# A change to a kernel

A Trainium2 kernel in raw Bass. Each change is traced through the code before it is run; then its result is given, and at the end why.

## The reference

~~~python
import numpy as np
import jax
import jax.numpy as jnp
def _softmax(x, axis=-1):
    return jax.nn.softmax(x, axis=axis)
def _gelu(x):
    return jax.nn.gelu(x, approximate=True)
def _silu(x):
    return jax.nn.silu(x)
def _sigmoid(x):
    return jax.nn.sigmoid(x)
def _layernorm(x, axis=-1, eps=1e-05):
    m = jnp.mean(x, axis=axis, keepdims=True)
    v = jnp.var(x, axis=axis, keepdims=True)
    return (x - m) / jnp.sqrt(v + eps)
def _scatter_add(tgt, idx, src, axis=0):
    return tgt.at[idx].add(src)
def _segment_sum(src, seg, n):
    return jax.ops.segment_sum(src, seg, n)
kernel_name = 'mk_xattn_seq_d1_seqx_r2_e184a8'
def setup_inputs(seed: int=0):
    np.random.seed(seed)
    _w = jnp.asarray
    def _rec_inputs():
        import jax
        import jax.numpy as jnp
        _rk = jax.random.key(seed)
        x = -0.0001108 + 0.9999 * jax.random.normal(jax.random.fold_in(_rk, 1), (2, 2048, 640), jnp.float32)
        _lenS = 2048 - jax.random.randint(jax.random.fold_in(_rk, 7), (2,), 0, max(1, 2048 // 4) + 1, jnp.int32)
        _lenS2 = 154 - jax.random.randint(jax.random.fold_in(_rk, 8), (2,), 0, max(1, 154 // 4) + 1, jnp.int32)
        _ctx_2048P = jax.random.normal(jax.random.fold_in(_rk, 11), (2, 16, 1024), jnp.float32)
        _ctx_2048c = jax.random.dirichlet(jax.random.fold_in(_rk, 511), 0.3 * jnp.ones((16,), jnp.float32), (2, 154))
        _ctx_2048t = jnp.einsum('bsk,bkd->bsd', _ctx_2048c, _ctx_2048P)
        _ctx_2048t = _ctx_2048t * jax.lax.rsqrt(jnp.mean(jnp.square(_ctx_2048t)) + 1e-12) * 0.953939
        ctx_2048 = -0.000395056 + 1.00006 * (_ctx_2048t + 0.3 * jax.random.normal(jax.random.fold_in(_rk, 611), (2, 154, 1024), jnp.float32))
        return (x, ctx_2048)
    x, ctx_2048 = _rec_inputs()
    def _L0_xattn_setup():
        import jax, jax.numpy as jnp
        import numpy as np
        NUM_HEADS = 20
        TEXT_LEN = 77
        IP_SCALE = 1.0
        def _attend(q, k, v, sm_scale):
            scores = jnp.einsum('bhsd,bhld->bhsl', q, k) * sm_scale
            probs = jax.nn.softmax(scores, axis=-1)
            return jnp.einsum('bhsl,bhld->bhsd', probs, v)
        def _split_heads(x, h):
            b, s, c = x.shape
            return x.reshape(b, s, h, c // h).transpose(0, 2, 1, 3)
        def _merge_heads(x):
            b, h, s, d = x.shape
            return x.transpose(0, 2, 1, 3).reshape(b, s, h * d)
        key = jax.random.key(seed)
        ks = jax.random.split(key, 8)
        B, S, C, CC, L = (8, 2048, 640, 1024, TEXT_LEN + 4)
        sd_q = 1.0 / np.sqrt(C)
        sd_kv = 1.0 / np.sqrt(CC)
        return {'hidden_states': jax.random.normal(ks[0], (B, S, C), jnp.float32), 'encoder_hidden_states': jax.random.normal(ks[1], (B, L, CC), jnp.float32), 'Wq': jax.random.normal(ks[2], (C, C), jnp.float32) * sd_q, 'Wk': jax.random.normal(ks[3], (C, CC), jnp.float32) * sd_kv, 'Wv': jax.random.normal(ks[4], (C, CC), jnp.float32) * sd_kv, 'Wk_ip': jax.random.normal(ks[5], (C, CC), jnp.float32) * sd_kv, 'Wv_ip': jax.random.normal(ks[6], (C, CC), jnp.float32) * sd_kv, 'Wo': jax.random.normal(ks[7], (C, C), jnp.float32) * sd_q, 'bo': jnp.zeros((C,), jnp.float32)}
    _L0_xattn_all = _L0_xattn_setup()
    _L0_xattn_in = {k: v for k, v in _L0_xattn_all.items() if k in ('Wq', 'Wk', 'Wv', 'Wk_ip', 'Wv_ip', 'Wo', 'bo')}
    del _L0_xattn_all
    return {'x': x, 'ctx_2048': ctx_2048, 'L0_xattn_Wq': _L0_xattn_in['Wq'], 'L0_xattn_Wk': _L0_xattn_in['Wk'], 'L0_xattn_Wv': _L0_xattn_in['Wv'], 'L0_xattn_Wk_ip': _L0_xattn_in['Wk_ip'], 'L0_xattn_Wv_ip': _L0_xattn_in['Wv_ip'], 'L0_xattn_Wo': _L0_xattn_in['Wo'], 'L0_xattn_bo': _L0_xattn_in['bo']}
def reference(x, ctx_2048, L0_xattn_Wq, L0_xattn_Wk, L0_xattn_Wv, L0_xattn_Wk_ip, L0_xattn_Wv_ip, L0_xattn_Wo, L0_xattn_bo):
    import jax
    import jax.numpy as jnp
    def _L0_xattn_ref(hidden_states, encoder_hidden_states, Wq, Wk, Wv, Wk_ip, Wv_ip, Wo, bo):
        import jax, jax.numpy as jnp
        import numpy as np
        NUM_HEADS = 20
        TEXT_LEN = 77
        IP_SCALE = 1.0
        def _attend(q, k, v, sm_scale):
            scores = jnp.einsum('bhsd,bhld->bhsl', q, k) * sm_scale
            probs = jax.nn.softmax(scores, axis=-1)
            return jnp.einsum('bhsl,bhld->bhsd', probs, v)
        def _split_heads(x, h):
            b, s, c = x.shape
            return x.reshape(b, s, h, c // h).transpose(0, 2, 1, 3)
        def _merge_heads(x):
            b, h, s, d = x.shape
            return x.transpose(0, 2, 1, 3).reshape(b, s, h * d)
        residual = hidden_states
        B, S, C = hidden_states.shape
        H = NUM_HEADS
        D = C // H
        sm_scale = 1.0 / jnp.sqrt(jnp.asarray(D, hidden_states.dtype))
        text = encoder_hidden_states[:, :TEXT_LEN, :]
        ip = encoder_hidden_states[:, TEXT_LEN:, :]
        q = _split_heads(hidden_states @ Wq.T, H)
        k = _split_heads(text @ Wk.T, H)
        v = _split_heads(text @ Wv.T, H)
        out_text = _merge_heads(_attend(q, k, v, sm_scale))
        k_ip = _split_heads(ip @ Wk_ip.T, H)
        v_ip = _split_heads(ip @ Wv_ip.T, H)
        out_ip = _merge_heads(_attend(q, k_ip, v_ip, sm_scale))
        out = out_text + IP_SCALE * out_ip
        out = out @ Wo.T + bo
        return out + residual
    x = _L0_xattn_ref(x, ctx_2048, L0_xattn_Wq, L0_xattn_Wk, L0_xattn_Wv, L0_xattn_Wk_ip, L0_xattn_Wv_ip, L0_xattn_Wo, L0_xattn_bo)
    return x
_drawn_inputs = setup_inputs
def setup_inputs(seed=0):
    import zlib
    import numpy as np
    out = dict(_drawn_inputs(seed))
    spreads = {'L0_xattn_bo': (0.0, 0.1)}
    factors = {}
    for name, (base, spread) in spreads.items():
        noise = np.random.default_rng([zlib.crc32(name.encode()), seed]).standard_normal(out[name].shape)
        drawn = base * np.exp(spread * noise) if base else spread * noise
        out[name] = jnp.asarray(drawn.astype(out[name].dtype))
    for name, factor in factors.items():
        out[name] = (out[name] * factor).astype(out[name].dtype)
    return out
~~~

## The kernel

This version passes the check below. Parts that the changes do not touch are left out, as marked.

~~~python
from contextlib import ExitStack
import numpy as np
import concourse.bass as bass
from concourse import mybir
ACT = mybir.ActivationFunctionType
ALU = mybir.AluOpType
AXIS = mybir.AxisListType
F32 = mybir.dt.float32
F32R = mybir.dt.float32r
P = 128
BATCHES, SEQ, C, CTX_C = 2, 2048, 640, 1024
HEADS, KEYS, BRANCHES = 20, 77, 2
D = C // HEADS
SCALE = float(np.float32(1.0) / np.sqrt(np.float32(D)))
GROUP = P // D
GROUPS = C // P
CTX_CHUNKS = CTX_C // P
N = 256
SUB = N // P
TILES = BATCHES * SEQ // N
STEPS = TILES // BATCHES
UNITS = TILES * GROUPS
BLK = GROUP * KEYS
SHIFT_ROW = 3 * D
STACK = SHIFT_ROW + BRANCHES
MAXES = SUB * BRANCHES
# ... lines 27 to 33 stand in the diff
        carry, c = divmod(c, GROUPS * BATCHES)
        self.t, self.c = t + carry, c
        self.batch, self.g = divmod(c, GROUPS)
        self.slot = c % 2
        self.fixed = isinstance(self.t, int)
    def plus(self, k):
        return Unit(self.t, self.c + k)
    def tile_plus(self, k):
        return Unit(self.t, self.c - self.g + k * GROUPS)
    def number(self, scale=1, plus=0):
        return self.t * (GROUPS * BATCHES * scale) + (self.c * scale + plus)
    def tile(self, scale=1, plus=0):
        return self.t * (BATCHES * scale) + (self.batch * scale + plus)
    def uses_of_slot(self, scale=1):
        return self.t * (GROUPS * BATCHES // 2 * scale) + (self.c // 2 + 1) * scale
    def exists(self):
        return not self.fixed or 0 <= self.t < STEPS
# ... lines 51 to 53 left out
def build(nc, x_d, ctx_d, wq_d, wk_d, wv_d, wo_d, bo_d, out_d):
    with ExitStack() as stack:
        def sbuf(name, shape, dt=F32, scope=stack):
            return scope.enter_context(nc.sbuf_tensor(name, shape, dt))
        def psum(name):
            return stack.enter_context(nc.psum_tensor(name, [P, 512], F32))
# ... lines 60 to 67 stand in the diff
        v = sbuf("v", [P, BRANCHES, BATCHES, C])
        bo = sbuf("bo", [P, GROUPS])
        ident = sbuf("ident", [P, P])
        sum_first = sbuf("sum_first", [P, D])
        sum_one = sbuf("sum_one", [P, 2 * D])
        low_rows = sbuf("low_rows", [P, 1])
        spread = sbuf("spread", [P, BRANCHES * GROUPS, GROUP, D], F32R)
        x_raw = sbuf("x_raw", [P, GROUPS, N])
        x_hi = sbuf("x_hi", [P, BATCHES, GROUPS, N], F32R)
        x_lo = sbuf("x_lo", [P, BATCHES, GROUPS, N], F32R)
        q_hi = sbuf("q_hi", [P, 2, N], F32R)
# ... lines 79 to 90 stand in the diff
        attn_lo = sbuf("attn_lo", [P, GROUPS, N], F32R)
        inv = sbuf("inv", [P, N])
        inv_hi = sbuf("inv_hi", [P, N], F32R)
        inv_parts = sbuf("inv_parts", [P, N], F32R)
        q_ps = psum("q_ps")
        x_ps = psum("x_ps")
        a_ps = [psum("a_ps0"), psum("a_ps1")]
        b_ps = [psum("b_ps0"), psum("b_ps1")]
# ... lines 99 to 110 stand in the diff
        consts = sem("consts")
        low_rows_done = sem("low_rows_done")
        shift_done = sem("shift_done")
# ... lines 114 to 122 stand in the diff
        q_acc = sem("q_acc")
        q_hi_done = sem("q_hi_done")
        q_top_done = sem("q_top_done")
        q_low_done = sem("q_low_done")
        q_third = [sem(f"q_third{s}") for s in range(2)]
        a_ready, a_drained = sem("a_ready"), sem("a_drained")
# ... lines 129 to 131 left out
        pv_drained = sem("pv_drained")
        inv_done = sem("inv_done")
        x_ready, x_drained = sem("x_ready"), sem("x_drained")
        attn_done = sem("attn_done")
        attn_hi_done, attn_lo_done = sem("attn_hi_done"), sem("attn_lo_done")
        res_loaded = sem("res_loaded")
# ... lines 138 to 144 stand in the diff
            def pair(t):
                for c in range(GROUPS * BATCHES):
                    emit(Unit(t, c))
            pair(0)
            with emit.engine.Fori(1, STEPS - 1) as t:
                pair(t)
            pair(STEPS - 1)
            for c in range(TAIL):
# ... lines 153 to 173 stand in the diff
                    sp.dma_start(q_stack[SHIFT_ROW + br:SHIFT_ROW + br + 1, u.slot].bitcast(F32),
                                 max_rows[br * GROUP:(br + 1) * GROUP, u.slot, :].bitcast(F32)).then_inc(max_in[u.slot], DMA)
            def store(u, m):
                wait(sp, x_drained, u.tile(X_ITEMS, GROUPS + m + 1))
                sp.dma_start(out_d[u.t, u.batch, :, m, :], res[:, m, :]).then_inc(stored, DMA)
            def third_block(u):
                wait(sp, q_top_done, u.number(1, 1))
                sp.dma_start(q_stack[2 * D:3 * D, u.slot].bitcast(F32),
                             q_stack[0:D, u.slot].bitcast(F32)).then_inc(q_third[u.slot], DMA)
            def emit(u):
# ... lines 184 to 186 left out
                    if tile.exists():
                        store(tile, m)
                if u.exists() and u.plus(1).exists():
                    maxima(u.plus(1))
                if u.exists() and u.plus(2).exists():
                    third_block(u.plus(2))
# ... lines 193 to 199 stand in the diff
                    sp.dma_start(x_raw[:], x_d[ahead.t, ahead.batch]).then_inc(x_loaded, DMA)
            third_block(Unit(0, 0))
            maxima(Unit(0, 0))
            third_block(Unit(0, 1))
            emit.engine = sp
            stages(emit)
            sp.wait_ge(stored, TILES * GROUPS * DMA)
        @block.gpsimd
        def _(pool):
            nc.gpsimd.memset(ident[:], 0.0).then_inc(consts, 1)
            pool.wait_ge(consts, 1)
            nc.gpsimd.affine_select(out=ident[:], in_=ident[:], compare_op=ALU.not_equal, fill=1.0, base=0,
                                    pattern=[[-1, P]], channel_multiplier=1).then_inc(consts, 1)
            nc.gpsimd.memset(sum_one[:], 0.0).then_inc(consts, 1)
            nc.gpsimd.memset(sum_first[:], 1.0).then_inc(consts, 1)
            pool.wait_ge(consts, 4)
            nc.gpsimd.memset(sum_one[:, D - 1:2 * D:HALF], 1.0).then_inc(consts, 1)
            for c in (0, HALF):
                nc.gpsimd.memset(sum_first[:, c + 1:c + BRANCHES * GROUPS], 0.0).then_inc(consts, 1)
            nc.gpsimd.memset(k_diag[:, 1].bitcast(F32), 0.0).then_inc(zeroed, 1)
            nc.gpsimd.memset(spread[:].bitcast(F32), 0.0).then_inc(consts, 1)
            for step, row in enumerate((0, HALF)):
                pool.wait_ge(consts, 8 + step)
                nc.gpsimd.affine_select(out=spread[:], in_=spread[:], compare_op=ALU.not_equal, fill=1.0, base=-row,
                                        pattern=[[-1, BRANCHES * GROUPS], [-D, GROUP], [0, D]],
                                        channel_multiplier=1).then_inc(consts, 1)
            def split_x(u):
                wait(pool, x_hi_done, u.tile(1, 1))
                nc.gpsimd.tensor_tensor(x_lo[:, u.batch], x_raw[:], x_hi[:, u.batch].bitcast(F32),
                                        ALU.subtract).then_inc(x_lo_done, 1)
# ... lines 230 to 235 left out
            def attn_low(u):
                wait(pool, attn_hi_done, u.number(1, 1))
                nc.gpsimd.tensor_tensor(attn_lo[:, u.g, :], attn[:, u.g, :], attn_hi[:, u.g, :].bitcast(F32),
                                        ALU.subtract).then_inc(attn_lo_done, 1)
            def emit(u):
                before, ahead = u.tile_plus(-1), u.tile_plus(1)
                if u.g == 0 and u.exists() and ahead.exists() and not (u.fixed and u.number() == 0):
                    split_x(ahead)
# ... lines 244 to 246 left out
                                        (add_branches, 4), (attn_low, 3), (attn_low, 4)]}.get(u.g, []):
                        step(before.plus(g))
            split_x(Unit(0, 0))
            split_x(Unit(0, GROUPS))
            emit.engine = pool
# ... lines 252 to 262 stand in the diff
                wait(act, q_low_done, u.number(1, -1))
                nc.scalar.activation(q_hi[:, u.slot, :], q_ps[:, 0:N], ACT.Copy).then_inc(q_hi_done, 1)
            def q_top(u, heads):
                wait(act, b_ready, u.number(GROUP, -GROUP))
                wait(act, q_hi_done, u.number(1, 1))
                for j in heads:
                    done = nc.scalar.activation(q_stack[0:D, u.slot, j, :],
                                                q_hi[j * D:(j + 1) * D, u.slot, :].bitcast(F32), ACT.Copy)
                    if j == GROUP - 1:
                        done.then_inc(q_top_done, 1)
            def exp(u, j):
                wait(act, b_ready, u.number(GROUP, j + 1))
                if j == 0:
                    wait(act, pv_ready, u.number())
                nc.scalar.activation(probs[0:KEYS, j, :], b_ps[j % 2][0:KEYS, :], ACT.Exp).then_inc(b_drained, 1)
            def keep_pv(u):
                wait(act, pv_ready, u.number(1, 1))
                wait(act, x_drained, u.tile(X_ITEMS, u.g + 1 - X_ITEMS))
                nc.scalar.activation(pv_sb[:, u.g, :], pv_ps[:], ACT.Copy).then_inc(pv_drained, 1)
            def split_x(u):
                wait(act, x_loaded, u.tile(DMA, DMA))
                wait(act, q_acc, u.number(1, -GROUPS))
                nc.scalar.activation(x_hi[:, u.batch], x_raw[:], ACT.Copy).then_inc(x_hi_done, 1)
            def attn_high(u):
                wait(act, attn_done, u.number(1, 1))
                nc.scalar.activation(attn_hi[:, u.g, :], attn[:, u.g, :], ACT.Copy).then_inc(attn_hi_done, 1)
            def emit(u):
# ... lines 290 to 305 left out
                    attn_parts(3, 4)
                if u.exists() and nxt.exists():
                    q_high(nxt)
                    q_top(nxt, range(GROUP))
                if u.g == 1:
# ... lines 311 to 348 stand in the diff
        def _(dve):
# ... lines 350 to 358 stand in the diff
            dve.wait_ge(shift_done, 1)
            for br in range(BRANCHES):
# ... lines 361 to 366 stand in the diff
                for j in range(GROUP):
                    rows = slice(j * D, (j + 1) * D)
                    done = nc.vector.tensor_tensor(q_stack[D:2 * D, u.slot, j, :], q_ps[rows, 0:N],
                                                   q_hi[rows, u.slot, :].bitcast(F32), ALU.subtract)
                done.then_inc(q_low_done, 1)
            def max_piece(u, k):
                item = u.number(A_ITEMS, k)
                sub, br = divmod(k, BRANCHES)
                wait(dve, a_ready, u.number(A_ITEMS, k + 1))
                bank = a_ps[(u.c * A_ITEMS + k) % 2]
                nc.vector.tensor_reduce(row_max[:, u.slot, sub, br * GROUP:(br + 1) * GROUP],
                                        bank[:, 0:BLK].rearrange("p (j n) -> p j n", j=GROUP), AXIS.X,
                                        ALU.max).then_inc(a_drained, 1)
            def max_turned(u):
                wait(dve, a_ready, u.number(A_ITEMS, A_ITEMS))
                wait(dve, max_in[u.slot], u.uses_of_slot(BRANCHES * DMA) - BRANCHES * DMA)
                nc.vector.tensor_copy(max_rows[:, u.slot, :],
                                      a_ps[(u.c * A_ITEMS + MAXES) % 2][0:BRANCHES * GROUP, 0:N]).then_inc(a_drained, 1)
            def invert_sums(u):
                wait(dve, pv_ready, u.number(1, GROUPS))
                wait(dve, x_ready, u.tile(X_ITEMS, GROUPS - X_ITEMS))
                nc.vector.reciprocal(inv[:], sum_ps[:, 0:N]).then_inc(inv_done, 1)
# ... lines 389 to 393 left out
            def normalise(u):
                wait(dve, x_ready, u.tile(X_ITEMS, u.g + 1))
                wait(dve, pv_drained, u.number(1, 1))
                wait(dve, attn_done, u.number(1, -1))
                nc.vector.tensor_tensor(scaled[:, u.slot, :], x_ps[:], pv_sb[:, u.g, :],
                                        ALU.mult).then_inc(x_drained, 1)
            def finish(u, m):
                wait(dve, x_ready, u.tile(X_ITEMS, GROUPS + m + 1))
                if m == 0:
                    wait(dve, res_loaded, u.tile(DMA, DMA))
                nc.vector.scalar_tensor_tensor(out=res[:, m, :], in0=x_ps[:, 0:N], scalar=bo[:, m:m + 1],
                                               in1=res[:, m, :], op0=ALU.add, op1=ALU.add).then_inc(x_drained, 1)
            def emit(u):
# ... lines 407 to 410 left out
                def end(what, k):
# ... lines 412 to 417 left out
                if u.g == 2:
                    end(normalise, 4)
                turn(2)
                turn(3)
                turn(MAXES)
# ... lines 423 to 426 left out
                if u.g == 1:
                    end(normalise, 2)
                if u.exists() and u.plus(2).exists():
                    q_low(u.plus(2))
                if u.g == 0:
                    end(normalise, 0)
                if u.g == 1:
# ... lines 434 to 468 stand in the diff
            stages(emit)
        @block.tensor
        def _(pe):
            def three_pass(out, hi, lo, moving_hi, moving_lo):
                steps = [(w, m, k) for w, m in ((hi, moving_hi), (lo, moving_hi), (hi, moving_lo)) for k in range(GROUPS)]
                for n, (w, m, k) in enumerate(steps):
                    yield lambda w=w, m=m, k=k, n=n: nc.tensor.matmul(
                        out, w(k), m(k), start=(n == 0), stop=(n == len(steps) - 1), skip_group_check=True)
            def project_q(u):
                cols = slice(u.g * P, (u.g + 1) * P)
                steps = list(three_pass(q_ps[:, 0:N], lambda k: wq_hi[:, k, cols], lambda k: wq_lo[:, k, cols],
                                        lambda k: x_hi[:, u.batch, k, :], lambda k: x_lo[:, u.batch, k, :]))
                def first():
                    if u.g == 0:
                        wait(pe, x_lo_done, u.tile(1, 1))
                    wait(pe, q_low_done, u.number())
                    steps[0]()
                return [first, *steps[1:-1], lambda: steps[-1]().then_inc(q_acc, 1)]
            def max_scores(u, k):
                sub, br = divmod(k, BRANCHES)
                if k == 0:
                    wait(pe, q_hi_done, u.number(1, 1))
                wait(pe, a_drained, u.number(A_ITEMS, k - 1))
                nc.tensor.matmul(a_ps[(u.c * A_ITEMS + k) % 2][:, 0:BLK], q_hi[:, u.slot, sub * P:(sub + 1) * P],
                                 k_diag[:, br, u.g, u.batch].rearrange("p j n -> p (j n)"),
                                 start=True, stop=True).then_inc(a_ready, 1)
            def turn_maxima(u):
                wait(pe, a_drained, u.number(A_ITEMS, MAXES))
                for sub in range(SUB):
                    done = nc.tensor.transpose(
                        a_ps[(u.c * A_ITEMS + MAXES) % 2][0:BRANCHES * GROUP, sub * P:(sub + 1) * P],
                        row_max[:, u.slot, sub, :], ident[:])
                done.then_inc(a_ready, 1)
            def scores(u, j):
                if j == 0:
                    wait(pe, q_low_done, u.number(1, 1))
                    wait(pe, q_third[u.slot], u.uses_of_slot(DMA))
                    wait(pe, max_in[u.slot], u.uses_of_slot(BRANCHES * DMA))
                wait(pe, b_drained, u.number(GROUP, j - 1))
                for br in range(BRANCHES):
                    done = nc.tensor.matmul(b_ps[j % 2][0:KEYS, br * N:(br + 1) * N],
                                            k_stack[0:STACK, br, u.g * GROUP + j, u.batch, :],
                                            q_stack[0:STACK, u.slot, j, :], start=True, stop=True)
                done.then_inc(b_ready, 1)
            def sums_and_pv(u):
                wait(pe, b_drained, u.number(GROUP, GROUP))
                if u.g == 0:
                    wait(pe, inv_done, u.tile(INV_STEPS, 1 - INV_STEPS))
                wait(pe, pv_drained, u.number())
                for br in range(BRANCHES):
                    c = BRANCHES * u.g + br
                    first = c == 0
# ... lines 521 to 525 left out
                for br in range(BRANCHES):
                    for j in range(GROUP):
                        h = u.g * GROUP + j
                        done = nc.tensor.matmul(pv_ps[j * D:(j + 1) * D, br * N:(br + 1) * N],
                                                v[:, br, u.batch, h * D:(h + 1) * D],
                                                probs[:, j, br * N:(br + 1) * N], start=True, stop=True)
                done.then_inc(pv_ready, 1)
            def spread_inverse(u):
# ... lines 534 to 536 left out
                for br in range(BRANCHES):
                    sel = spread[:, BRANCHES * u.g + br].rearrange("p j d -> p (j d)")
                    done = nc.tensor.matmul(x_ps[:, br * N:(br + 1) * N], sel, inv_parts[:], start=True, stop=True)
                done.then_inc(x_ready, 1)
            def project_out(u, m):
                cols = slice(m * P, (m + 1) * P)
                steps = list(three_pass(x_ps[:, 0:N], lambda k: wo_hi[:, k, cols], lambda k: wo_lo[:, k, cols],
# ... lines 544 to 549 stand in the diff
                def first_low():
                    if m == 0:
                        wait(pe, attn_lo_done, u.number(1, GROUPS))
                    steps[2 * GROUPS]()
                return [first, *steps[1:2 * GROUPS], first_low, *steps[2 * GROUPS + 1:-1],
                        lambda: steps[-1]().then_inc(x_ready, 1)]
            def emit(u):
# ... lines 557 to 587 left out
                find_max(MAXES)
# ... lines 589 to 591 left out
                run(out)
                if u.exists():
                    sums_and_pv(u)
                if u.g == 0:
                    spread_to(0)
                if u.g == 1:
# ... lines 598 to 646 stand in the diff
def kernel(x, ctx_2048, L0_xattn_Wq, L0_xattn_Wk, L0_xattn_Wv, L0_xattn_Wk_ip, L0_xattn_Wv_ip, L0_xattn_Wo, L0_xattn_bo):
    import concourse.bacc as bacc
# ... lines 649 to 655 stand in the diff
        "x_in": np.ascontiguousarray(x.reshape(BATCHES, STEPS, N, GROUPS, P).transpose(1, 0, 4, 3, 2)),
        "ctx_in": np.ascontiguousarray(ctx.reshape(BATCHES, BRANCHES, KEYS, CTX_CHUNKS, P).transpose(4, 3, 1, 0, 2)),
        "wq_in": chunked(L0_xattn_Wq),
        "wk_in": np.stack([chunked(L0_xattn_Wk), chunked(L0_xattn_Wk_ip)]),
        "wv_in": np.stack([chunked(L0_xattn_Wv), chunked(L0_xattn_Wv_ip)]),
        "wo_in": chunked(L0_xattn_Wo),
        "bo_in": np.ascontiguousarray(np.asarray(L0_xattn_bo).reshape(GROUPS, P).T),
    }
    nc = bacc.Bacc("TRN2", target_bir_lowering=False, num_devices=1)
    args = [nc.dram_tensor(name, a.shape, mybir.dt.from_np(a.dtype), kind="ExternalInput").ap()
            for name, a in arrays.items()]
    out = nc.dram_tensor("y_out", (STEPS, BATCHES, P, GROUPS, N), F32, kind="ExternalOutput").ap()
    build(nc, *args, out)
    y = run_bass_kernel_spmd(nc, [arrays], core_ids=[0]).results[0]["y_out"]
    return np.ascontiguousarray(y.transpose(1, 0, 4, 3, 2)).reshape(BATCHES, SEQ, C)
~~~

## The check

Each version is built for the chip and then run in the instruction-level simulator with its race detector on. The run must end, and the outputs must be finite and agree with the reference within bounds. A version can fail by a data race, a semaphore race, a deadlock, NaN or inf, wrong values, a read of memory that it has not written, or a refusal by the build. The simulator fills memory that was never written with NaN and refuses most reads of bytes that still belong to an earlier tile. The race detector takes semaphore waits and drains, with what follows from them, as order. Queue order serves between TensorE's matmuls and transposes, except in the row-tile case below; on another engine it does not order a compute instruction's write after an earlier compute instruction's read, whatever the distance. It also counts as data races, when nothing orders them, two engines on one PSUM bank and 32-partition quadrant, reads included; two matmuls from different row tiles of one tiling mode into one bank and quadrant; and two Pool instructions in which different Q7 cores both read or both write the same 16 partitions, the cores being counted from each operand's start partition. A wait on an engine's compute instruction covers its earlier compute instructions. Most reads of SBUF or PSUM bytes last written under another tensor's name are refused, padding included.

## Change 1, to the kernel above

~~~diff
--- before.py
+++ after.py
@@ -27,7 +27,7 @@
 A_ITEMS = MAXES + 1
 X_ITEMS = 2 * GROUPS
 HALF = D // 2
-V_COLS = C // 2
+PIECES = [(0, 1), (1, 2), (2, 4), (4, 6), (6, 8)]
 DMA = 16
 class Unit:
     def __init__(self, t, c):
@@ -60,8 +60,11 @@
         def sem(name):
             return stack.enter_context(nc.semaphore(name))
         wq_hi = sbuf("wq_hi", [P, GROUPS, C], F32R)
+        wo_hi = sbuf("wo_hi", [P, GROUPS, C], F32R)
+        with ExitStack() as raw:
+            wq_raw = sbuf("wq_raw", [P, GROUPS, C], scope=raw)
+            wo_raw = sbuf("wo_raw", [P, GROUPS, C], scope=raw)
         wq_lo = sbuf("wq_lo", [P, GROUPS, C], F32R)
-        wo_hi = sbuf("wo_hi", [P, GROUPS, C], F32R)
         wo_lo = sbuf("wo_lo", [P, GROUPS, C], F32R)
         k_stack = sbuf("k_stack", [P, BRANCHES, HEADS, BATCHES, KEYS], F32R)
         k_diag = sbuf("k_diag", [P, BRANCHES, GROUPS, BATCHES, GROUP, KEYS], F32R)
@@ -79,12 +82,14 @@
         q_stack = sbuf("q_stack", [P, 2, GROUP, N], F32R)
         row_max = sbuf("row_max", [P, 2, SUB, BRANCHES * GROUP])
         max_rows = sbuf("max_rows", [BRANCHES * GROUP, 2, N], F32R)
-        stage = [sbuf(f"stage{i}", [P, CTX_CHUNKS * C]) for i in range(2)]
+        stage = [sbuf(f"stage{i}", [P, CTX_CHUNKS * C]) for i in range(BRANCHES)]
         probs = stage[0][:, 0:GROUP * BRANCHES * N].rearrange("p (j n) -> p j n", j=GROUP)
         scaled = stage[0][:, GROUP * BRANCHES * N:][:, 0:2 * BRANCHES * N].rearrange("p (s n) -> p s n", s=2)
         pv_sb = stage[1][:, 0:GROUPS * BRANCHES * N].rearrange("p (g n) -> p g n", g=GROUPS)
         attn = stage[1][:, GROUPS * BRANCHES * N:][:, 0:GROUPS * N].rearrange("p (g n) -> p g n", g=GROUPS)
         res = stage[1][:, GROUPS * (BRANCHES + 1) * N:][:, 0:GROUPS * N].rearrange("p (g n) -> p g n", g=GROUPS)
+        v_chan = [stage[0][:, (GROUP + 2) * BRANCHES * N + br * GROUPS * BATCHES * KEYS:][:, 0:GROUPS * BATCHES * KEYS].rearrange("p (g n) -> p g n", g=GROUPS)
+                  for br in (0, 1)]
         with ExitStack() as before:
             ctx = sbuf("ctx", [P, CTX_CHUNKS, BRANCHES, BATCHES, KEYS], scope=before)
         attn_hi = sbuf("attn_hi", [P, GROUPS, N], F32R)
@@ -99,12 +104,11 @@
         pv_ps = psum("pv_ps")
         sum_ps = psum("sum_ps")
         x_loaded = sem("x_loaded")
-        wq_loaded = sem("wq_loaded")
-        ctx_loaded = sem("ctx_loaded")
+        wq_loaded, wo_loaded = sem("wq_loaded"), sem("wo_loaded")
         bo_loaded = sem("bo_loaded")
-        wk_loaded = [sem(f"wk_loaded{br}") for br in range(BRANCHES)]
-        wv_loaded = [sem(f"wv_loaded{br}") for br in range(BRANCHES)]
-        wo_loaded = sem("wo_loaded")
+        ctx_loaded = [sem(f"ctx_loaded{n}") for n in range(len(PIECES))]
+        wk_loaded = [[sem(f"wk_loaded{br}_{n}") for n in range(len(PIECES))] for br in range(BRANCHES)]
+        wv_loaded = [[sem(f"wv_loaded{br}_{n}") for n in range(len(PIECES))] for br in range(BRANCHES)]
         wq_hi_done, wq_lo_done = sem("wq_hi_done"), sem("wq_lo_done")
         wo_hi_done, wo_lo_done = sem("wo_hi_done"), sem("wo_lo_done")
         zeroed = sem("zeroed")
@@ -114,9 +118,11 @@
         k_acc = sem("k_acc")
         k_hi_done = sem("k_hi_done")
         k_lo_done = sem("k_lo_done")
-        k_copied = sem("k_copied")
+        k_copied = [sem(f"k_copied{n}") for n in range(2)]
         v_acc = sem("v_acc")
-        v_done = [sem(f"v_done{half}") for half in range(2)]
+        v_kept = [sem(f"v_kept{n}") for n in range(2)]
+        v_turned = sem("v_turned")
+        v_done = [sem(f"v_done{n}") for n in range(2)]
         v_zeroed = sem("v_zeroed")
         probs_zeroed = sem("probs_zeroed")
         x_hi_done, x_lo_done = sem("x_hi_done"), sem("x_lo_done")
@@ -138,7 +144,11 @@
         stored = sem("stored")
         INV_STEPS = 3
         K_ITEMS = BRANCHES * GROUPS
-        V_ITEMS = BRANCHES * BATCHES * (C // V_COLS)
+        k_banks = [a_ps, b_ps]
+        v_banks = [[pv_ps, sum_ps], b_ps]
+        turn_banks = [x_ps, pv_ps]
+        def group_cols(g):
+            return slice(g // 2 * BATCHES * KEYS, (g // 2 + 1) * BATCHES * KEYS)
         TAIL = GROUPS + 2
         block = stack.enter_context(nc.Block())
         def stages(emit):
@@ -153,21 +163,24 @@
                 emit(Unit(STEPS, c))
         @block.sync
         def _(sp):
+            def pieces(weights, br, loaded, with_ctx=False):
+                w = stage[br][:].rearrange("p (k c) -> p k c", k=CTX_CHUNKS)
+                for n, (first, end) in enumerate(PIECES):
+                    if with_ctx:
+                        sp.dma_start(ctx[:, first:end], ctx_d[:, first:end]).then_inc(ctx_loaded[n], DMA)
+                    sp.dma_start(w[:, first:end], weights[br, :, first:end]).then_inc(loaded[br][n], DMA)
+            pieces(wk_d, 0, wk_loaded, with_ctx=True)
+            pieces(wk_d, 1, wk_loaded)
+            sp.dma_start(wq_raw[:], wq_d).then_inc(wq_loaded, DMA)
             sp.dma_start(x_raw[:], x_d[0, 0]).then_inc(x_loaded, DMA)
-            sp.dma_start(stage[0][:, 0:GROUPS * C], wq_d).then_inc(wq_loaded, DMA)
-            sp.dma_start(ctx[:], ctx_d).then_inc(ctx_loaded, DMA)
-            sp.dma_start(stage[1][:], wk_d[0]).then_inc(wk_loaded[0], DMA)
             sp.dma_start(bo[:], bo_d).then_inc(bo_loaded, DMA)
-            sp.wait_ge(wq_lo_done, 1)
-            sp.dma_start(stage[0][:], wk_d[1]).then_inc(wk_loaded[1], DMA)
+            sp.wait_ge(k_acc, 1)
+            pieces(wv_d, 0, wv_loaded)
+            sp.wait_ge(k_acc, 2)
+            pieces(wv_d, 1, wv_loaded)
+            sp.dma_start(wo_raw[:], wo_d).then_inc(wo_loaded, DMA)
             sp.wait_ge(x_lo_done, 1)
             sp.dma_start(x_raw[:], x_d[0, 1]).then_inc(x_loaded, DMA)
-            sp.wait_ge(k_acc, GROUPS)
-            sp.dma_start(stage[1][:], wv_d[0]).then_inc(wv_loaded[0], DMA)
-            sp.wait_ge(k_acc, K_ITEMS)
-            sp.dma_start(stage[0][:], wv_d[1]).then_inc(wv_loaded[1], DMA)
-            sp.wait_ge(v_acc, V_ITEMS // 2)
-            sp.dma_start(stage[1][:, 0:GROUPS * C], wo_d).then_inc(wo_loaded, DMA)
             def maxima(u):
                 wait(sp, a_drained, u.number(A_ITEMS, A_ITEMS))
                 for br in range(BRANCHES):
@@ -193,7 +206,7 @@
                 if u.g == 1 and before.exists():
                     wait(sp, stored, before.tile(GROUPS * DMA))
                     if before.fixed and before.number() == 0:
-                        sp.wait_ge(wo_lo_done, 1)
+                        sp.wait_ge(v_acc, BRANCHES)
                     sp.dma_start(res[:], x_d[before.t, before.batch]).then_inc(res_loaded, DMA)
                 if u.g == 1 and u.exists() and ahead.exists():
                     wait(sp, x_lo_done, u.tile(1, 2))
@@ -252,11 +265,6 @@
             stages(emit)
         @block.scalar
         def _(act):
-            act.wait_ge(x_loaded, DMA)
-            nc.scalar.activation(x_hi[:, 0], x_raw[:], ACT.Copy).then_inc(x_hi_done, 1)
-            act.wait_ge(wq_loaded, DMA)
-            nc.scalar.activation(wq_hi[:], stage[0][:, 0:GROUPS * C].rearrange("p (k c) -> p k c", k=GROUPS),
-                                 ACT.Copy).then_inc(wq_hi_done, 1)
             def q_high(u):
                 wait(act, q_acc, u.number(1, 1))
                 wait(act, a_ready, u.number(A_ITEMS, -A_ITEMS))
@@ -311,38 +319,58 @@
                     attn_parts(0, 1)
                 if u.g == GROUPS - 1 and u.exists() and ahead.exists():
                     split_x(ahead)
-            act.wait_ge(zeroed, 2)
-            for item in range(K_ITEMS):
+                if u.fixed and u.number() in range(GROUPS):
+                    weight_high(wo_hi[:, u.g], wo_raw[:, u.g], wo_loaded, wo_hi_done)
+            def weight_high(hi, raw, loaded, done):
+                act.wait_ge(loaded, DMA)
+                nc.scalar.activation(hi, raw, ACT.Copy).then_inc(done, 1)
+            def keys_high(item):
                 br, g = divmod(item, GROUPS)
-                act.wait_ge(k_acc, item + 1)
+                act.wait_ge(k_acc, br + 1)
+                if g >= 2:
+                    act.wait_ge(k_lo_done, item - 1)
                 for j in range(GROUP):
                     rows = slice(j * D, (j + 1) * D)
                     done = nc.scalar.activation(
                         k_diag[rows, br, g, :, j, :],
-                        a_ps[item % 2][rows, 0:BATCHES * KEYS].rearrange("p (b n) -> p b n", b=BATCHES),
+                        k_banks[br][g % 2][rows, group_cols(g)].rearrange("p (b n) -> p b n", b=BATCHES),
                         ACT.Copy, scale=SCALE)
                 done.then_inc(k_hi_done, 1)
                 act.wait_ge(k_hi_done, item + 1)
                 for j in range(GROUP):
-                    nc.scalar.activation(k_stack[0:D, br, g * GROUP + j], k_diag[j * D:(j + 1) * D, br, g, :, j, :].bitcast(F32),
-                                         ACT.Copy).then_inc(k_copied, 1)
-                if item == 0:
-                    q_high(Unit(0, 0))
-                    q_top(Unit(0, 0), range(GROUP))
-            q_high(Unit(0, 1))
-            q_top(Unit(0, 1), range(GROUP))
+                    nc.scalar.activation(k_stack[0:D, br, g * GROUP + j],
+                                         k_diag[j * D:(j + 1) * D, br, g, :, j, :].bitcast(F32),
+                                         ACT.Copy).then_inc(k_copied[0], 1)
+            def keep_v(br):
+                act.wait_ge(v_acc, br + 1)
+                nc.scalar.activation(v_chan[br][:, 0::2],
+                                     v_banks[br][0][:, 0:3 * BATCHES * KEYS].rearrange("p (g n) -> p g n", g=3),
+                                     ACT.Copy).then_inc(v_kept[0], 1)
+            def place_v(item):
+                br, g = divmod(item, GROUPS)
+                act.wait_ge(v_turned, item + 1)
+                nc.scalar.activation(v[0:KEYS, br, :, g * P:(g + 1) * P],
+                                     turn_banks[0][0:KEYS, 0:BATCHES * P].rearrange("p (b c) -> p b c", b=BATCHES),
+                                     ACT.Copy).then_inc(v_done[0], 1)
+            act.wait_ge(zeroed, 2)
+            for item in range(GROUPS):
+                keys_high(item)
+            weight_high(wq_hi[:], wq_raw[:], wq_loaded, wq_hi_done)
+            split_x(Unit(0, 0))
+            for item in range(GROUPS, K_ITEMS):
+                keys_high(item)
+            keep_v(0)
+            q_high(Unit(0, 0))
+            q_top(Unit(0, 0), range(GROUP))
+            keep_v(1)
+            act.wait_ge(v_zeroed, 1)
+            for item in range(0, K_ITEMS, 2):
+                place_v(item)
+                if item == GROUPS - 1:
+                    q_high(Unit(0, 1))
+                    q_top(Unit(0, 1), range(GROUP))
             split_x(Unit(0, GROUPS))
-            act.wait_ge(v_zeroed, 1)
-            for item in range(0, V_ITEMS, 2):
-                br, b, half = item // 4, item // 2 % 2, item % 2
-                act.wait_ge(v_acc, item + 1)
-                nc.scalar.activation(v[0:KEYS, br, b, half * V_COLS:(half + 1) * V_COLS],
-                                     b_ps[half][0:KEYS, 0:V_COLS], ACT.Copy).then_inc(v_done[half], 1)
-            act.wait_ge(wo_loaded, DMA)
-            nc.scalar.activation(wo_hi[:], stage[1][:, 0:GROUPS * C].rearrange("p (k c) -> p k c", k=GROUPS),
-                                 ACT.Copy).then_inc(wo_hi_done, 1)
             act.wait_ge(probs_zeroed, 1)
-            act.wait_ge(wo_lo_done, 1)
             emit.engine = act
             stages(emit)
         @block.vector
@@ -350,9 +378,6 @@
             nc.vector.memset(k_diag[:, 0].bitcast(F32), 0.0).then_inc(zeroed, 1)
             nc.vector.memset(k_stack[SHIFT_ROW:STACK].bitcast(F32), 1.0).then_inc(shift_done, 1)
             nc.vector.memset(v[64:P], 0.0).then_inc(v_zeroed, 1)
-            dve.wait_ge(wq_hi_done, 1)
-            nc.vector.tensor_tensor(wq_lo[:], stage[0][:, 0:GROUPS * C].rearrange("p (k c) -> p k c", k=GROUPS),
-                                    wq_hi[:].bitcast(F32), ALU.subtract).then_inc(wq_lo_done, 1)
             dve.wait_ge(consts, 2)
             nc.vector.tensor_reduce(low_rows[:], ident[:].rearrange("p (j d) -> p j d", j=GROUP)[:, :, HALF:], AXIS.XY,
                                     ALU.add, negate=True).then_inc(low_rows_done, 1)
@@ -361,6 +386,9 @@
                 pick = ident[SHIFT_ROW:STACK, SHIFT_ROW + br:SHIFT_ROW + br + 1]
                 nc.vector.tensor_scalar(k_stack[SHIFT_ROW:STACK, br], k_stack[SHIFT_ROW:STACK, br].bitcast(F32),
                                         pick, -1.0, ALU.mult, ALU.mult).then_inc(shift_done, 1)
+            def weight_low(hi, raw, lo, hi_done, count, done):
+                dve.wait_ge(hi_done, count)
+                nc.vector.tensor_tensor(lo, raw, hi.bitcast(F32), ALU.subtract).then_inc(done, 1)
             def q_low(u):
                 wait(dve, q_hi_done, u.number(1, 1))
                 wait(dve, b_ready, u.number(GROUP, -GROUP))
@@ -434,35 +462,49 @@
                     end(normalise, 3)
                 for m in {2: (0, 1), 3: (2,), 4: (3,)}.get(u.g, ()):
                     end(finish, m)
-            for item in range(K_ITEMS):
+                if u.fixed and u.number() in range(GROUPS):
+                    weight_low(wo_hi[:, u.g], wo_raw[:, u.g], wo_lo[:, u.g], wo_hi_done, u.g + 1, wo_lo_done)
+            def keys_low(item):
                 br, g = divmod(item, GROUPS)
                 dve.wait_ge(k_hi_done, item + 1)
                 for j in range(GROUP):
                     rows = slice(j * D, (j + 1) * D)
                     done = nc.vector.scalar_tensor_tensor(
                         out=k_stack[2 * D:3 * D, br, g * GROUP + j],
-                        in0=a_ps[item % 2][rows, 0:BATCHES * KEYS].rearrange("p (b n) -> p b n", b=BATCHES),
+                        in0=k_banks[br][g % 2][rows, group_cols(g)].rearrange("p (b n) -> p b n", b=BATCHES),
                         scalar=SCALE, in1=k_diag[rows, br, g, :, j, :].bitcast(F32), op0=ALU.mult, op1=ALU.subtract)
                 done.then_inc(k_lo_done, 1)
                 for j in range(GROUP):
                     nc.vector.tensor_copy(k_stack[D:2 * D, br, g * GROUP + j],
-                                          k_diag[j * D:(j + 1) * D, br, g, :, j, :].bitcast(F32)).then_inc(k_copied, 1)
-                if item == 0:
-                    q_low(Unit(0, 0))
+                                          k_diag[j * D:(j + 1) * D, br, g, :, j, :].bitcast(F32)).then_inc(k_copied[1], 1)
+            def keep_v(br):
+                dve.wait_ge(v_acc, br + 1)
+                nc.vector.tensor_copy(v_chan[br][:, 1::2],
+                                      v_banks[br][1][:, 0:2 * BATCHES * KEYS].rearrange("p (g n) -> p g n", g=2)
+                                      ).then_inc(v_kept[1], 1)
+            def place_v(item):
+                br, g = divmod(item, GROUPS)
+                dve.wait_ge(v_turned, item + 1)
+                nc.vector.tensor_copy(v[0:KEYS, br, :, g * P:(g + 1) * P],
+                                      turn_banks[1][0:KEYS, 0:BATCHES * P].rearrange("p (b c) -> p b c", b=BATCHES)
+                                      ).then_inc(v_done[1], 1)
+            for item in range(GROUPS):
+                keys_low(item)
+            weight_low(wq_hi[:], wq_raw[:], wq_lo[:], wq_hi_done, 1, wq_lo_done)
+            for item in range(GROUPS, K_ITEMS):
+                keys_low(item)
+            keep_v(0)
+            q_low(Unit(0, 0))
+            nc.vector.memset(probs[64:P], 0.0).then_inc(probs_zeroed, 1)
             for k in range(MAXES):
                 max_piece(Unit(0, 0), k)
             max_turned(Unit(0, 0))
-            q_low(Unit(0, 1))
+            keep_v(1)
             dve.wait_ge(v_zeroed, 1)
-            for item in range(1, V_ITEMS, 2):
-                br, b, half = item // 4, item // 2 % 2, item % 2
-                dve.wait_ge(v_acc, item + 1)
-                nc.vector.tensor_copy(v[0:KEYS, br, b, half * V_COLS:(half + 1) * V_COLS],
-                                      b_ps[half][0:KEYS, 0:V_COLS]).then_inc(v_done[half], 1)
-            nc.vector.memset(probs[64:P], 0.0).then_inc(probs_zeroed, 1)
-            dve.wait_ge(wo_hi_done, 1)
-            nc.vector.tensor_tensor(wo_lo[:], stage[1][:, 0:GROUPS * C].rearrange("p (k c) -> p k c", k=GROUPS),
-                                    wo_hi[:].bitcast(F32), ALU.subtract).then_inc(wo_lo_done, 1)
+            for item in range(1, K_ITEMS, 2):
+                place_v(item)
+                if item == GROUPS - 2:
+                    q_low(Unit(0, 1))
             dve.wait_ge(bo_loaded, DMA)
             dve.wait_ge(low_rows_done, 1)
             emit.engine = dve
@@ -544,6 +586,8 @@
                                         lambda k: attn_hi[:, k, :], lambda k: attn_lo[:, k, :]))
                 def first():
                     if m == 0:
+                        if u.fixed and u.number() == 0:
+                            pe.wait_ge(wo_lo_done, GROUPS)
                         wait(pe, attn_hi_done, u.number(1, GROUPS))
                     wait(pe, x_drained, u.tile(X_ITEMS, GROUPS + m))
                     steps[0]()
@@ -598,49 +642,51 @@
                     spread_to(3)
                 if u.g == 2 and before.exists():
                     run(project_out(before, 1))
-            def project_k(item):
+            def project_ctx(banks, weights_loaded, br, pieces, done_sem):
+                w = stage[br][:].rearrange("p (k c) -> p k c", k=CTX_CHUNKS)
+                for n in pieces:
+                    pe.wait_ge(ctx_loaded[n], DMA)
+                    pe.wait_ge(weights_loaded[br][n], DMA)
+                    for k in range(*PIECES[n]):
+                        for g in range(GROUPS):
+                            done = nc.tensor.matmul(banks[g % 2][:, group_cols(g)], w[:, k, g * P:(g + 1) * P],
+                                                    ctx[:, k, br].rearrange("p b n -> p (b n)"), start=(k == 0 and g < 2),
+                                                    stop=(k == CTX_CHUNKS - 1), skip_group_check=True)
+                    if k == CTX_CHUNKS - 1:
+                        done.then_inc(done_sem, 1)
+            def turn_v(item):
                 br, g = divmod(item, GROUPS)
-                if item % GROUPS == 0:
-                    pe.wait_ge(wk_loaded[br], DMA)
+                pe.wait_ge(v_kept[g % 2], br + 1)
                 if item >= 2:
-                    pe.wait_ge(k_lo_done, item - 1)
-                wk = stage[(br + 1) % 2][:].rearrange("p (k c) -> p k c", k=CTX_CHUNKS)
-                for k in range(CTX_CHUNKS):
-                    done = nc.tensor.matmul(a_ps[item % 2][:, 0:BATCHES * KEYS], wk[:, k, g * P:(g + 1) * P],
-                                            ctx[:, k, br].rearrange("p b n -> p (b n)"),
-                                            start=(k == 0), stop=(k == CTX_CHUNKS - 1))
-                done.then_inc(k_acc, 1)
-            def project_v(item):
-                br, b, half = item // 4, item // 2 % 2, item % 2
-                if item % 4 == 0:
-                    pe.wait_ge(wv_loaded[br], DMA)
-                if item >= 2:
-                    pe.wait_ge(v_done[half], item // 2)
-                wv = stage[(br + 1) % 2][:].rearrange("p (k c) -> p k c", k=CTX_CHUNKS)
-                for k in range(CTX_CHUNKS):
-                    done = nc.tensor.matmul(b_ps[half][0:KEYS, 0:V_COLS], ctx[:, k, br, b, :],
-                                            wv[:, k, half * V_COLS:(half + 1) * V_COLS],
-                                            start=(k == 0), stop=(k == CTX_CHUNKS - 1))
-                done.then_inc(v_acc, 1)
+                    pe.wait_ge(v_done[item % 2], item // 2)
+                for b in range(BATCHES):
+                    done = nc.tensor.transpose(turn_banks[item % 2][0:KEYS, b * P:(b + 1) * P],
+                                               v_chan[br][:, g, b * KEYS:(b + 1) * KEYS], ident[:])
+                done.then_inc(v_turned, 1)
+            early, middle, late = (0, 1, 2), (3,), (4,)
+            for br in range(BRANCHES):
+                project_ctx(k_banks[br], wk_loaded, br, early + middle + late, k_acc)
+            project_ctx(v_banks[0], wv_loaded, 0, early + middle + late, v_acc)
             pe.wait_ge(wq_lo_done, 1)
             for step in project_q(Unit(0, 0)):
                 step()
-            pe.wait_ge(ctx_loaded, DMA)
-            for item in range(K_ITEMS):
-                project_k(item)
-            pe.wait_ge(k_hi_done, K_ITEMS)
             pe.wait_ge(k_lo_done, K_ITEMS)
+            project_ctx(v_banks[1], wv_loaded, 1, early, v_acc)
+            for k in range(MAXES):
+                max_scores(Unit(0, 0), k)
+            project_ctx(v_banks[1], wv_loaded, 1, middle, v_acc)
+            pe.wait_ge(consts, 10)
+            turn_maxima(Unit(0, 0))
+            project_ctx(v_banks[1], wv_loaded, 1, late, v_acc)
+            for item in range(GROUPS):
+                turn_v(item)
             for step in project_q(Unit(0, 1)):
                 step()
-            for k in range(MAXES):
-                max_scores(Unit(0, 0), k)
-            pe.wait_ge(consts, 10)
-            turn_maxima(Unit(0, 0))
-            for item in range(V_ITEMS):
-                project_v(item)
-            for half in range(2):
-                pe.wait_ge(v_done[half], V_ITEMS // 2)
-            pe.wait_ge(k_copied, K_ITEMS * BRANCHES * GROUP)
+            for item in range(GROUPS, K_ITEMS):
+                turn_v(item)
+            for n in range(2):
+                pe.wait_ge(v_done[n], K_ITEMS // 2)
+                pe.wait_ge(k_copied[n], K_ITEMS * GROUP)
             pe.wait_ge(shift_done, 1 + BRANCHES)
             emit.engine = pe
             stages(emit)
@@ -649,7 +695,7 @@
     from concourse.bass_utils import run_bass_kernel_spmd
     def chunked(w):
         w = np.asarray(w)
-        return np.ascontiguousarray(w.T.reshape(w.shape[1] // P, P, w.shape[0]).transpose(1, 0, 2)).reshape(P, -1)
+        return np.ascontiguousarray(w.T.reshape(w.shape[1] // P, P, w.shape[0]).transpose(1, 0, 2))
     x = np.asarray(x)
     ctx = np.asarray(ctx_2048)
     arrays = {
~~~

### Trace

1. Hunks in order.
- `PIECES` replaces `V_COLS`.
- `wq_raw`, `wo_raw` are opened and closed in a `raw` scope; `wq_lo`, `wo_lo` are allocated right after.
- `v_chan[br]` is a new view of `stage[0]`.
- Per-piece load semaphores; `k_copied`, `v_kept`, `v_done` per engine; `v_turned`.
- `k_banks`, `v_banks`, `turn_banks`, `group_cols`.
- SP: piecewise loads; `wv` behind `k_acc`; `res` load behind `v_acc`.
- ACT: `keys_high`, `keep_v`, `place_v`, `weight_high`; the `wo_lo_done` wait goes.
- DVE: `weight_low`, `keys_low`, `keep_v`, `place_v`; the `probs` memset moves up.
- PE: `project_ctx`, `turn_v`, a `wo_lo_done` wait in `project_out`.
- `chunked` keeps three dimensions.

2. Aliasing. The `raw` scope frees its two tensors of [128, 5, 640] fp32, and `wq_lo`, `wo_lo` have the same size, so the layout aims at `wq_lo` on `wq_raw` and `wo_lo` on `wo_raw`. Is a raw tensor read after its bytes are written as `lo`? `weight_low(wq_hi[:], wq_raw[:], wq_lo[:], ...)` is one instruction reading and writing the same offsets, after `wq_hi_done` 1, which ACT raises when its read of `wq_raw` is complete. For `wo`, slice `g` is read by ACT, `wo_hi_done` reaches `g+1`, then DVE reads `wo_raw[:, g]` and writes `wo_lo[:, g]`; slices g = 0..4 are disjoint. No raw slice is read again. PE reads `wo_lo` behind `pe.wait_ge(wo_lo_done, GROUPS)`, five increments from units 0..4. No SBUF growth.

3. `v_chan` in `stage[0]` (5120 columns). `probs` is 0:2048, `scaled` 2048:3072, `v_chan[0]` 3072:3842, `v_chan[1]` 3842:4612. These fit and are disjoint. `stage[0]` holds `wv[0]` until `v_acc` 1. Both `keep_v(0)` wait for `v_acc` 1, and the `probs[64:P]` memset follows DVE's `keep_v(0)`, so PE's reads are over. The `wv[0]` DMAs were awaited by PE piece by piece before that.

4. `stage` reloads. `k_acc` 1 ends the reads of `wk[0]` in `stage[0]`, `k_acc` 2 those of `wk[1]` in `stage[1]`; SP waits for each before `pieces(wv_d, ...)`. `res` in `stage[1]` waits for `v_acc` 2. `pv_sb` is written by ACT after `keep_v(1)` waited for `v_acc` 2. `attn_hi` lies over `ctx` and is written in the stages, after the same wait. Every piece has its own semaphore with one DMA.

5. `x_loaded` takes two prologue DMAs; `sp.wait_ge(x_lo_done, 1)` lies between them, and ACT's `split_x(Unit(0, 0))` waits for 16. Its `q_acc` wait has value −5; the stage code passes such values through the same `wait` helper, whose body is left out.

6. Accumulation in `project_ctx`. `group_cols`: g 0,1 → 0:154, g 2,3 → 154:308, g 4 → 308:462, within 512. `start` is set for k = 0, g = 0 (bank 0) and g = 1 (bank 1). The Trainium skill, "PSUM — Partial Sum Buffer", states that the first start clears the bits of the whole bank on the written quadrants, and later groups on disjoint columns then overwrite first and add afterwards. All outputs span 128 partitions and the columns are disjoint. For `v_banks[1]` the interleaved `max_scores` and `turn_maxima` start only in `a_ps`, so the bits in `b_ps` survive.

7. ACT and DVE on key banks. Item i uses bank `g % 2`. DVE item i waits for `k_hi_done` i+1. ACT with g ≥ 2 waits for `k_lo_done` item−1, meaning DVE finished item−2 on the same bank: item 2 needs 1, item 4 needs 3, item 9 needs 8. Items 5 and 6 open `b_ps0`, `b_ps1`, untouched by DVE so far; DVE item 4 sits on `a_ps0`. No shared bank.

8. Bank reuse by PE. `pe.wait_ge(k_lo_done, K_ITEMS)` precedes the V writes to `b_ps` and `max_scores` on `a_ps`; it covers ACT's reads through `k_hi_done`. `pv_ps`, `sum_ps` are fresh for V branch 0. `keep_v(0)`: ACT on `pv_ps` (g 0,2,4 → `0::2`), DVE on `sum_ps` (g 1,3 → `1::2`). `keep_v(1)`: ACT `b_ps0`, DVE `b_ps1`.

9. Does `turn_v(1)` overwrite `pv_ps` before ACT's `keep_v(0)` read it? It waits only for `v_kept[1]`, but `turn_v(0)` waited for `v_kept[0]` 1 earlier on PE. For branch 1, item 5 (g 0) waits `v_kept[0]` 2, item 6 (g 1) `v_kept[1]` 2. Bank parity is `item % 2`: even items `x_ps` to ACT, odd items `pv_ps` to DVE. Item 2 needs `v_done[0]` 1, item 5 `v_done[1]` 2 (items 1, 3), item 9 `v_done[1]` 4. Finals are 5 each, `K_ITEMS // 2`. `k_copied[n]` reaches 10 × 4 = 40. `ident` is covered by `consts` 10 before the first transpose. Transposing [128, 77] gives [77, 128] fp32 at columns `b*128`, placed in `v[0:77, br, b, g*128:]`, the layout `sums_and_pv` reads.

10. Writes to `v` against `memset(v[64:P])`: both engines wait for `v_zeroed` before `place_v`. The first stage's `scores` writes `b_ps` after `v_kept` 2 on both engines was seen by PE; `sum_ps` after `v_kept[1]` 1.

11. Deadlock? PE `project_q(0,0)` needs `wq_lo_done` and `x_lo_done` 1: ACT items 0–4, `wq_hi`, `split_x`, all reachable from `k_acc` 1 and loads. ACT: `keep_v(0)`, `q_high(0,0)` on `q_acc` 1, `keep_v(1)` on `v_acc` 2. PE's `turn_maxima` needs `a_drained` 4 from DVE's `max_piece`, placed before `keep_v(1)`; `q_low(0,0)` needs `q_hi_done` 1, raised before ACT's `keep_v(1)`. `project_q(0,1)` follows item 4; ACT runs `q_high(0,1)` after `place_v(4)`; DVE runs `q_low(0,1)` after `place_v(3)`. `turn_v(4)` needs `v_done[0]` 2, `turn_v(5)` comes after `q_acc` 2 and needs `v_done[1]` 2, raised before DVE blocks in `q_low`. The chain resolves. SP's `x_lo_done` 1 wait follows `k_acc` 2, which needs nothing from later SP work. `split_x(Unit(0, 5))` needs `x_loaded` 32 and `q_acc` 0.

12. `x_raw` reload waits `x_lo_done` 1, covering ACT's read through `x_hi_done`. `k_diag` reads by `max_scores`: `k_lo_done` 10 implies `k_hi_done` 10, replacing the removed wait. `k_diag` zeroing is awaited by `zeroed` 2.

13. Same-engine neighbours. `keys_low` writes `k_stack[64:96]` and `[32:64]`, apart from the shift rows 96:98. Its SBUF input and PSUM input are of different memories. `weight_low` has both inputs at partition 0. DVE's `keep_v(1)` and ACT's write alternate 154-column blocks of `v_chan`, disjoint bytes. `probs[64:P]` is zeroed before ACT's `exp` through `probs_zeroed`. The removed ACT wait on `wo_lo_done` guarded `stage[1]`, which no longer holds `wo`.

14. No fault follows from the printed lines. The riskiest new access is the in-place `weight_low` of `wo_raw[:, g]` into `wo_lo[:, g]`, closed by `dve.wait_ge(hi_done, count)` and slice-by-slice reads; next is the shared-bank accumulation, closed by `start=(k == 0 and g < 2)`. The forecast is a pass.

Verdict before the run: it passes the check (chance of passing: 77 in 100).

### Result

The version passed the check.

## Why change 1 passed

A near version gave wrong values:

~~~text
output 0 (2, 2048, 640): relative error 1.840e-01 (under 2e-2 is asked for); farthest at (0, 126, 611): 1.3118751049041748 for 0.21653521060943604
~~~

From that version to this one:

~~~diff
--- before.py
+++ after.py
@@ -651,5 +651,5 @@
                         for g in range(GROUPS):
                             done = nc.tensor.matmul(banks[g % 2][:, group_cols(g)], w[:, k, g * P:(g + 1) * P],
-                                                    ctx[:, k, br].rearrange("p b n -> p (b n)"), start=(k == 0),
+                                                    ctx[:, k, br].rearrange("p b n -> p (b n)"), start=(k == 0 and g < 2),
                                                     stop=(k == CTX_CHUNKS - 1), skip_group_check=True)
                     if k == CTX_CHUNKS - 1:
~~~

The weakest place is `project_ctx`, where five accumulation groups are open at once in two banks: g = 0, 2, 4 in `banks[0]` at columns 0:154, 154:308, 308:462, and g = 1, 3 in `banks[1]`. The `k` loop lies outside the `g` loop.

The deciding rule is in the Trainium skill, "PSUM — Partial Sum Buffer". A start clears the written-bits of the whole bank on the written quadrants, and a matmul without a start overwrites where the bit is clear and adds where it is set. `start=(k == 0 and g < 2)` starts each bank once, so g = 2, 3, 4 overwrite at k = 0 and add afterwards.

With `start=(k == 0)`, g = 2 clears the bits of g = 0, g = 3 those of g = 1, and g = 4 those of g = 0 and g = 2. At k = 1 groups 0, 1, 2 overwrite, and lose 128 of 1024 context channels in keys and values of both branches, for heads 0 to 11. That gives finite wrong numbers, as the message reports. The message names no instruction, and `Wo` mixes all heads into element 611, but the `start` condition is the only thing that differs between the version that failed and the one that passed.

The earlier `project_k` used `start=(k == 0)` safely because it finished all eight chunks of one group before the next start. The new version on a chip: not run.

The trace in hindsight. The forecast was right. Step 6 decided it, with the right rule and the right columns, although step 14 ranked that place second, behind the in-place `weight_low`.

Step 5 rested on the left-out body of `wait` for the value −5. Step 2 inferred that `wq_lo` and `wo_lo` land exactly on `wq_raw` and `wo_raw`, and step 4 inferred that `attn_hi` lies over `ctx`. Steps 4 and 10 relied on the partly left-out `emit` bodies for the order inside the stages. The pass shows that the simulator reported no race, stale read or deadlock at these places; it does not show the addresses.

To carry over. When a change interleaves several accumulation groups in one PSUM bank and quadrant, list the matmuls per bank in issue order. Check that only the first one in each bank and quadrant carries `start` (or, on trn2, that a memset to 0 comes first and none carries it) and that the groups use disjoint columns.
